# A change to a kernel

A Trainium2 kernel in raw Bass for eight cores. Each change is traced through the code before it is run; then its result is given, and at the end why.

## The inputs

From the reference program:

~~~python
kernel_name = 'mk_seq_postln_d1_jaxref_1024_cd1a77'
~~~

The reference program's inputs, by name, type and shape, before any split over the cores:

~~~text
L0_attn_x: float32 [16, 2048, 1024]
L0_attn_w_qkv: float32 [1024, 3072]
L0_attn_w_out: float32 [2048, 1024]
L0_attn_alpha: float32 [16]
L0_attn_beta: float32 [16]
L0_ffn_w_gate: int32 [3072, 1024]
L0_ffn_w_up: int32 [3072, 1024]
L0_ffn_w_down: int32 [1024, 3072]
~~~

## The kernel

This version passes the check below. Parts that the changes do not touch are left out, as marked.

~~~python
import numpy as np
import ml_dtypes
from contextlib import ExitStack
import concourse.bass as bass
import concourse.mybir as mybir
from concourse.bass_utils import run_bass_kernel_spmd
F32 = mybir.dt.float32
BF16 = mybir.dt.bfloat16
I32 = mybir.dt.int32
AF = mybir.ActivationFunctionType
OP = mybir.AluOpType
NCORE = 8
SEQ = 2
T = 2048
DM = 1024
NH = 16
ST = 512
NST = T // ST
NCH = ST // 128
NJ = DM // 128
NU = 3072 // 128
NCK = NU // 2
NPR = NJ // 2
NSG = SEQ * NST
NR = 6
W_STEPS = 2 * NJ
N_STEPS = NU
NSTEP = NSG * W_STEPS + (NSG - 1) * N_STEPS
S127_2 = float(np.float32(1.0) / (np.float32(127.0) * np.float32(127.0)))
INV_EPS = 1.0e6
CV = {
# ... lines 32 to 38 left out
PE_PRO = ("k0 q0 v0 k1 den0.0 den0.1 q1 v1 k2 den1.0 den1.1 q2 v2 tx0 tx1 k3 "
          "den2.0 den2.1 q3 v3 tx2 tx3 den3.0 den3.1 wp0.5")
PE_CY = ("k0 w0 v0 w1 q0 ty0 ty1 n0.0 den0.0 n0.1 den0.1 ty2 ty3 k1 n1.0 n1.1 v1 q1 "
# ... lines 42 to 44 left out
ACT_PRO = ("cq0 cq1 ek0 cq2 cq3 eq0 cq4 rc0.0 rc0.1 ek1 cq5 cq6 eq1 cq7 "
           "rc1.0 rc1.1 ek2 cq8 cq9 eq2 ex0 ex1 cq10 rc2.0 rc2.1 ek3 cq11 eq3 "
           "ex2 ex3 cwp0 "
           "cwp1 rc3.0 rc3.1 cwp2 cwp3 cwp4 cwp5")
ACT_CY = ("ek0 cwo6 cwo7 sqa0 eq0 sqa1 ey0 ey1 rc0.0 rc0.1 ey2 ey3 ek1 sqb0 eq1 sqb1 "
# ... lines 50 to 52 left out
DVE_PRO = ("kphi0 sk0.0 sk0.1 qphi0 dr0.0 dr0.1 kv0 sv0.0 sv0.1 stc0 nu0.0 "
# ... lines 54 to 58 left out
DVE_CY = ("kphi0 sk0.0 sk0.1 z0.0 z0.1 z0.2 z0.3 kv0 sv0.0 sv0.1 z1.0 z1.1 "
# ... lines 60 to 67 left out
PE_END = ("w0 w1 n0.0 n0.1 n1.0 n1.1 g0 g1 g2 g3 g4 g5 g6 g7 g8 g9 g10 g11 "
          "g12 g13 g14 g15 g16 g17 g18 g19 g20 g21 g22 g23 f0 f1 f2 f3")
ACT_END = ("sqa0 sqa1 s0 s1 sqb0 s2 sqb1 s3 s4 s5 s6 s7 s8 s9 s10 s11 s12 s13 "
           "s14 s15 s16 s17 s18 s19 s20 s21 s22 s23 fsq0 fsq1 fsq2 fsq3")
DVE_END = ("z0.0 z0.1 z0.2 z0.3 z1.0 z1.1 nma0 z1.2 z1.3 nma1 y0 y1 r0.0 r0.1 "
# ... lines 73 to 76 left out
FROM_NEXT = ("k", "v", "q", "den", "ek", "eq", "rc", "kphi", "sk", "kv", "sv",
             "qphi", "dr", "stc", "nu", "of", "cq", "cwp", "wp", "tx",
             "ex")
FROM_LAST = ("n", "r", "nmb", "sqb", "o")
def steps(pro, cyc, end):
    for cy in range(-1, NSG):
        for tok in (pro if cy < 0 else cyc if cy + 1 < NSG else end).split():
            kind = tok.rstrip("0123456789.")
            nums = tok[len(kind):].split(".")
            sg = cy
            if kind in FROM_NEXT:
                sg = cy + 1
            elif kind in FROM_LAST:
                sg = cy - 1
            if 0 <= sg < NSG:
                yield kind, sg, int(nums[0]), int(nums[-1])
def w_step(sg, h2, j):
    return (0 if sg == 0 else W_STEPS + 40 * (sg - 1)) + h2 * NJ + j
def n_step(sg, h2, m):
    return W_STEPS + 40 * sg + (W_STEPS if sg + 1 < NSG else 0) + h2 * NCK + m
def ring_source(n):
    if n < W_STEPS:
        return "w", 0, n // NJ, n % NJ
    sg, r = divmod(n - W_STEPS, 40)
    if sg + 1 < NSG:
        if r < W_STEPS:
            return "w", sg + 1, r // NJ, r % NJ
        r -= W_STEPS
    return "n", sg, r // NCK, r % NCK
def g_last(m):
    return 1 if m % 3 == 2 else 0
def u_last(m):
    return 2 + m % 3
def d_last(i):
    return 2 + i // 2 % 3
def gu_cast(kind, M):
    last = g_last if kind == "g" else u_last
    return M // NCK <= last(M % NCK)
def gu_stored(kind, M):
    last = g_last if kind == "g" else u_last
    return M // NCK == last(M % NCK)
def is_cast(n):
    kind, sg, h2, i = ring_source(n)
    return sg == 0 if kind == "w" else sg <= d_last(h2 * NCK + i)
def is_stored(n):
    kind, sg, h2, i = ring_source(n)
    return sg == (0 if kind == "w" else d_last(h2 * NCK + i))
def ring_loads(n):
    return sum(not is_cast(k) for k in range(n % NR, n + 1, NR))
def gu_loads(kind, M):
    return sum(not gu_cast(kind, k) for k in range(M % 3, M + 1, 3))
def gu_tiles(M):
    for kind in "gu":
        if gu_cast(kind, M):
            yield kind, M, 0
            yield kind, M, 1
def pool_tiles():
    for M in range(3):
        yield from gu_tiles(M)
    for sg in range(NSG):
        for M in range(NCK * sg + 3, min(NCK * sg + 15, NCK * NSG)):
            yield from gu_tiles(M)
        for i in range(N_STEPS):
            if sg <= d_last(i):
                yield "d", sg, i
TILES = list(pool_tiles())
TILE_NO = {t: n for n, t in enumerate(TILES)}
def build_nc():
    nc = bass.Bass("TRN2", target_bir_lowering=False,
                   dynamic_dma_scratch_size=8192)
    x_in = nc.dram_tensor("x", [SEQ, T, DM], F32, kind="ExternalInput").ap()
    wq_in = nc.dram_tensor("wq", [12, 128, 2048], F32,
                           kind="ExternalInput").ap()
    wo_in = nc.dram_tensor("wo", [W_STEPS, 128, 1024], F32,
                           kind="ExternalInput").ap()
    wg_in = nc.dram_tensor("wg", [NCK, 128, 2048], I32,
                           kind="ExternalInput").ap()
    wu_in = nc.dram_tensor("wu", [NCK, 128, 2048], I32,
                           kind="ExternalInput").ap()
    wd_in = nc.dram_tensor("wd", [N_STEPS, 128, 1024], I32,
                           kind="ExternalInput").ap()
    ab_in = nc.dram_tensor("ab", [1, 2 * NH], F32, kind="ExternalInput").ap()
    cv_in = nc.dram_tensor("cv", [128, 8], F32, kind="ExternalInput").ap()
    ident_in = nc.dram_tensor("ident", [128, 128], BF16,
                              kind="ExternalInput").ap()
    bones_in = nc.dram_tensor("bones", [128, 128], BF16,
                              kind="ExternalInput").ap()
    ones1_in = nc.dram_tensor("ones1", [1, 128], F32, kind="ExternalInput").ap()
    out_d = nc.dram_tensor("out", [SEQ, T, DM], F32, kind="ExternalOutput").ap()
    wq_s = nc.dram_tensor("wq_s", [12, 128, 2048], BF16, kind="Internal").ap()
    wg_s = nc.dram_tensor("wg_s", [NCK, 128, 2048], BF16, kind="Internal").ap()
    wu_s = nc.dram_tensor("wu_s", [NCK, 128, 2048], BF16, kind="Internal").ap()
    wo_s = nc.dram_tensor("wo_s", [W_STEPS, 128, 1024], BF16,
                          kind="Internal").ap()
    wd_s = nc.dram_tensor("wd_s", [N_STEPS, 128, 1024], BF16,
# ... lines 172 to 174 left out
    def sb(name, cols, dt, parts=128):
        return e(nc.sbuf_tensor(name, [parts, cols], dt))
# ... lines 177 to 185 left out
    wq_buf = sb("wq_buf", 3 * 2048, BF16)
    wg_buf = sb("wg_buf", 3 * 2048, BF16)
    wu_buf = sb("wu_buf", 3 * 2048, BF16)
    ring = sb("ring", NR * 1024, BF16)
    xT = sb("xT", NJ * ST, BF16)
    work = sb("work", NCH * DM, F32)
# ... lines 192 to 199 left out
    y1T = sb("y1T", NJ * ST, BF16)
    xy = [sb(f"xy{i}", NCH * DM, BF16) for i in range(3)]
    sgb = [sb(f"sgb{i}", ST, BF16) for i in range(4)]
    hbuf = sb("hbuf", NU * ST, BF16)
    junk = sb("junk", DM, BF16)
    pst = sb("pst", 4 * 1024, I32)
    stat = sb("stat", 48, F32)
    for name, (idx, val) in CV.items():
        nc.const_aps.register(F32, val, cv_sb[:, idx:idx + 1])
    A_ps = e(nc.psum_tensor("A_ps", [128, 1024], F32))
    B_ps = e(nc.psum_tensor("B_ps", [128, 1024], F32))
    C_ps = e(nc.psum_tensor("C_ps", [128, 1024], F32))
    D_ps = e(nc.psum_tensor("D_ps", [128, 1024], F32))
    def bank(c):
        return (C_ps, D_ps)[c // 2][:, (c % 2) * 512:(c % 2) * 512 + 512]
    def w_bank(sg, h2, c):
        if sg == NSG - 1 and h2 == 1:
            return f_bank(c // 2, c % 2)
        return bank(c)
    def n_bank(sg, h2, c):
        return w_bank(sg + 1, h2, c)
    def f_bank(c, h2):
        return (A_ps, B_ps, C_ps, D_ps)[c][:, h2 * 512:h2 * 512 + 512]
    def f_tile(i):
        if i < 8:
            return pst[:, i * 512:i * 512 + 512].bitcast(BF16)
        if i < 16:
            return runs[:, (i - 8) * 512:(i - 8) * 512 + 512].bitcast(BF16)
        if i < 22:
            return wq_buf[:, (i - 16) * 1024:(i - 16) * 1024 + 1024]
        return ebuf[:, (i - 22) * 512:(i - 22) * 512 + 512].bitcast(BF16)
    def t_bank(c):
        return bank(c).bitcast(BF16).rearrange("p (j t) -> p j t", j=NJ)
    def t_cols(dst, c):
        return dst.ap().rearrange("p (j t) -> p j t", j=NJ)[
            :, :, c * 128:(c + 1) * 128]
    def sem(name):
        return e(nc.semaphore(name))
    s_const = sem("s_const")
    s_x0 = [sem(f"s_x0{i}") for i in range(NCH)]
    s_ast = [sem(f"s_ast{i}") for i in range(3)]
    s_pst = [sem(f"s_pst{i}") for i in range(4)]
# ... lines 242 to 244 left out
    s_wq = [sem(f"s_wq{i}") for i in range(3)]
    s_wg = [sem(f"s_wg{i}") for i in range(3)]
    s_wu = [sem(f"s_wu{i}") for i in range(3)]
    s_ring = [sem(f"s_ring{i}") for i in range(NR)]
    s_out = sem("s_out")
    s_wdl = sem("s_wdl")
    s_fin = sem("s_fin")
    st_wq = [sem(f"st_wq{i}") for i in range(12)]
    st_wo = [sem(f"st_wo{i}") for i in range(8)]
    st_wg = [sem(f"st_wg{i}") for i in range(12)]
    st_wu = [sem(f"st_wu{i}") for i in range(12)]
    st_wd = [sem(f"st_wd{i}") for i in range(N_STEPS)]
    p_bc = sem("p_bc")
    p_tx = sem("p_tx")
    p_ty = sem("p_ty")
    p_k = sem("p_k")
    p_v = sem("p_v")
    p_q = sem("p_q")
    p_den = sem("p_den")
    p_ring = sem("p_ring")
    p_g = sem("p_g")
    p_u = sem("p_u")
    p_f = sem("p_f")
    g_cast = sem("g_cast")
    a_cast = sem("a_cast")
# ... lines 270 to 281 left out
    v_x0 = sem("v_x0")
    v_ex = sem("v_ex")
# ... lines 284 to 287 left out
    v_q = sem("v_q")
# ... lines 289 to 301 left out
    def cvap(name, parts=128):
        return cv_sb[0:parts, CV[name][0]:CV[name][0] + 1]
    def ast(i):
        return hbuf[:, i % 3 * 4096:i % 3 * 4096 + 4096].bitcast(F32)
    def ring_stored(eng, n):
        kind, sg, h2, i = ring_source(n)
        if is_stored(n) and kind == "w":
            eng.wait_ge(st_wo[(h2 * NJ + i) // 2], 16)
        elif is_stored(n):
            eng.wait_ge(st_wd[h2 * NCK + i], 16)
    def x_t(sg):
        return xT if sg else y1T
    def two(ap):
        return ap.rearrange("p (o t) -> p o t", o=2)
    def q_twice(a, jj):
        return qb[a % 2][:, jj * 512:(jj + 1) * 512].rearrange(
            "p (o t) -> p o t", o=1).broadcast_to([128, 2, 512])
    def ks_runs(jj):
        return runs[:, jj * 2048 + 1024:jj * 2048 + 2048]
    def kv_runs(jj):
        return runs[:, jj * 2048:jj * 2048 + 1024]
    block = e(nc.Block())
    @block.sync
    def _(s):
        for dst, src in ((cv_sb, cv_in), (bones_sb, bones_in),
                         (ident_sb, ident_in), (ones1_sb, ones1_in), (ab_sb, ab_in)):
            s.dma_start(out=dst[:], in_=src).then_inc(s_const, 16)
        def stage_a(i):
            if i >= 3:
                s.wait_ge(a_cast, i - 2)
            for half in range(2):
                src = (wq_in[i][:, half * 1024:half * 1024 + 1024] if i < 12
                       else wo_in[2 * (i - 12) + half])
                s.dma_start(out=ast(i)[:, half * 1024:half * 1024 + 1024],
                            in_=src).then_inc(s_ast[i % 3], 16)
        def stage_p(n):
            if n >= len(TILES):
                return
            if n >= 4:
                s.wait_ge(g_cast, n - 3)
            kind, M, a = TILES[n]
            if kind == "d":
                src = wd_in[a]
            else:
                src = (wg_in if kind == "g" else wu_in)[M % NCK][
                    :, a * 1024:a * 1024 + 1024]
            s.dma_start(out=pst[:, n % 4 * 1024:n % 4 * 1024 + 1024],
                        in_=src).then_inc(s_pst[n % 4], 16)
        def fill_a(i):
            s.wait_ge(a_cast, i + 1)
            if i < 12:
                t = i % 3
                s.dma_start(out=wq_s[i],
                            in_=wq_buf[:, t * 2048:(t + 1) * 2048]).then_inc(
                                st_wq[i], 16)
            else:
                n = 2 * (i - 12)
                s.dma_start(
                    out=wo_s[n:n + 2].rearrange("s p f -> p s f"),
                    in_=ring[:, n % NR * 1024:(n % NR + 2) * 1024].rearrange(
                        "p (s f) -> p s f", s=2)).then_inc(st_wo[n // 2], 16)
            if i + 3 < 20:
                stage_a(i + 3)
        def fill_p(n):
            s.wait_ge(g_cast, n + 1)
            stage_p(n + 4)
        def x_transpose(sg):
            s.wait_ge(s_xbf[sg], 64)
            s.wait_ge(p_q, 4 * sg)
            for c in range(NCH):
                s.dma_start(
                    out=t_cols(xT, c),
                    in_=xy[sg % 3][:, c * DM:(c + 1) * DM].rearrange(
                        "p (j f) -> p j f", j=NJ),
                    transpose=True).then_inc(s_xt, 16)
        def y1_transpose(sg):
            for c in range(NCH):
                s.wait_ge(v_y1, sg * 4 + c + 1)
                s.wait_ge(p_u, NU * sg)
                s.dma_start(
                    out=t_cols(y1T, c),
                    in_=xy[sg % 3][:, c * DM:(c + 1) * DM].rearrange(
                        "p (j f) -> p j f", j=NJ),
                    transpose=True).then_inc(s_yt, 16)
        def load_wq(idx, t):
            i = 3 * (idx % NPR) + t
            s.wait_ge(st_wq[i], 16)
            s.wait_ge((p_k, p_q, p_v)[t], idx)
            s.dma_start(out=wq_buf[:, t * 2048:(t + 1) * 2048],
                        in_=wq_s[i]).then_inc(s_wq[t], 16)
        def load_gu(M):
            sg, m = divmod(M, NCK)
            slot = M % 3
            for kind, buf, src, st, used, done in (
                    ("g", wg_buf, wg_s, st_wg, p_g, s_wg),
                    ("u", wu_buf, wu_s, st_wu, p_u, s_wu)):
                here = buf[:, slot * 2048:(slot + 1) * 2048]
                if gu_cast(kind, M):
                    for a in range(2):
                        fill_p(TILE_NO[kind, M, a])
                    if gu_stored(kind, M):
                        s.dma_start(out=src[m], in_=here).then_inc(st[m], 16)
                else:
                    s.wait_ge(st[m], 16)
                    if gu_stored(kind, M - 3):
                        s.wait_ge(st[(M - 3) % NCK], 16)
                    s.wait_ge(used, 2 * (M - 2))
                    s.dma_start(out=here, in_=src[m]).then_inc(done[slot], 16)
        def load_ring(n):
            kind, sg, h2, i = ring_source(n)
            here = ring[:, n % NR * 1024:(n % NR + 1) * 1024]
            if kind == "w":
                i += h2 * NJ
                if sg == 0:
                    if i % 2 == 1:
                        fill_a(12 + n // 2)
                    return
                s.wait_ge(st_wo[i // 2], 16)
            else:
                i += h2 * NCK
                if sg <= d_last(i):
                    fill_p(TILE_NO["d", sg, i])
                    if sg == d_last(i):
                        s.dma_start(out=wd_s[i], in_=here).then_inc(
                            st_wd[i], 16)
                    return
                s.wait_ge(st_wd[i], 16)
            s.wait_ge(p_ring, n - NR + 1)
            ring_stored(s, n - NR)
            s.dma_start(out=here, in_=(wo_s if kind == "w" else wd_s)[i]
                        ).then_inc(s_ring[n % NR], 16)
        def load_f(i):
            if i == 0:
                s.wait_ge(g_cast, len(TILES))
            elif i == 8:
                s.wait_ge(v_of, 2 * NPR * NSG)
            elif i == 16:
                for used in (p_k, p_q, p_v):
                    s.wait_ge(used, NPR * NSG)
            elif i == 22:
                s.wait_ge(v_q, NPR * NSG)
            s.wait_ge(st_wd[i], 16)
            s.dma_start(out=f_tile(i), in_=wd_s[i]).then_inc(s_wdl, 16)
        def store_last(c):
            r0 = (NST - 1) * ST + c * 128
            s.wait_ge(v_o, 4 * (NSG - 1) + c + 1)
            s.dma_start(out=out_d[SEQ - 1, r0:r0 + 128, :],
                        in_=work[:, c * DM:(c + 1) * DM]).then_inc(s_fin, 16)
        stage_a(0)
        for c in range(NCH):
            s.dma_start(out=work[:, c * DM:(c + 1) * DM],
                        in_=x_in[0, c * 128:c * 128 + 128, :]).then_inc(
                            s_x0[c], 16)
        stage_a(1)
        stage_a(2)
        for i in range(9):
            fill_a(i)
        for i in range(9, 13):
            fill_a(i)
        load_wq(NPR, 0)
        fill_a(13)
        load_wq(NPR, 1)
        load_wq(NPR, 2)
        for n in range(4):
            stage_p(n)
        for i in range(14, 18):
            fill_a(i)
        load_gu(0)
        load_gu(1)
        for kind, sg, a, b in steps("", PE_CY, PE_END):
# ... lines 472 to 489 left out
            elif kind == "g" and a % 2 == 1:
                M = sg * NCK + a // 2 + 3
# ... lines 492 to 500 left out
    def _(g):
        def cast_x(sg):
            sq, st = divmod(sg, NST)
            if sg >= 3:
                g.wait_ge(v_r2, 8 * (sg - 2))
            for c in range(NCH):
                r0 = st * ST + c * 128
                g.dma_start(out=xy[sg % 3][:, c * DM:(c + 1) * DM],
                            in_=x_in[sq, r0:r0 + 128, :]).then_inc(
                                s_xbf[sg], 16)
        def cast(n, dst):
            g.wait_ge(s_pst[n % 4], 16 * (n // 4 + 1))
            g.tensor_copy(dst, pst[:, n % 4 * 1024:n % 4 * 1024 + 1024]
                          ).then_inc(g_cast, 1)
        def cast_gu(M):
            for kind, _, a in gu_tiles(M):
                used, st, buf = ((p_g, st_wg, wg_buf) if kind == "g"
                                 else (p_u, st_wu, wu_buf))
                if M >= 3:
                    g.wait_ge(used, 2 * (M - 2))
                    if gu_stored(kind, M - 3):
                        g.wait_ge(st[(M - 3) % NCK], 16)
                o = M % 3 * 2048 + a * 1024
                cast(TILE_NO[kind, M, a], buf[:, o:o + 1024])
        def cast_d(sg, i):
            n = n_step(sg, 0, 0) + i
            g.wait_ge(p_ring, n - NR + 1)
            ring_stored(g, n - NR)
            cast(TILE_NO["d", sg, i],
                 ring[:, n % NR * 1024:(n % NR + 1) * 1024])
        def store_out(sg):
            sq, st = divmod(sg, NST)
            for c in range(NCH):
                r0 = st * ST + c * 128
                g.wait_ge(v_o, 4 * sg + c + 1)
                g.dma_start(out=out_d[sq, r0:r0 + 128, :],
                            in_=work[:, c * DM:(c + 1) * DM]).then_inc(
                                s_out, 16)
        g.wait_ge(v_q, 2)
        cast_x(1)
        for M in range(3):
            cast_gu(M)
        for sg in range(NSG):
            for M in range(NCK * sg + 3, min(NCK * sg + 15, NCK * NSG)):
                cast_gu(M)
                if sg == 0 and M == 5:
                    cast_x(2)
                if sg and M == NCK * sg + 4:
                    store_out(sg - 1)
                    if sg + 2 < NSG:
                        cast_x(sg + 2)
            for i in range(N_STEPS):
                if sg <= d_last(i):
                    cast_d(sg, i)
        g.wait_ge(s_out, 64 * (NSG - 1))
    @block.tensor
    def _(t):
# ... lines 558 to 561 left out
        def qkv_group(sg, slot, ps):
            for sub in range(2):
                woff = slot * 2048 + sub * 1024
                for ki in range(NJ):
                    m = t.matmul(
                        ps[:, sub * 512:sub * 512 + 512],
                        wq_buf[:, woff + ki * 128:woff + (ki + 1) * 128],
                        x_t(sg)[:, ki * ST:(ki + 1) * ST],
                        start=(ki == 0), stop=(ki == NJ - 1))
            return m
        def transposes(src, c, done):
            for j in range(NJ):
                m = t.transpose(t_bank(c)[:, j, :],
                                src[:, c * DM + j * 128:c * DM + j * 128 + 128],
                                ident_sb[:])
            m.then_inc(done, 1)
        def wq_ready(idx, slot):
            if idx < NPR:
                t.wait_ge(a_cast, 3 * idx + slot + 1)
            else:
                t.wait_ge(s_wq[slot], 16 * (idx - 3))
        def ring_ready(n):
            if n < W_STEPS:
                t.wait_ge(a_cast, 12 + n // 2 + 1)
            elif is_cast(n):
                _, sg, h2, i = ring_source(n)
                t.wait_ge(g_cast, TILE_NO["d", sg, h2 * NCK + i] + 1)
            else:
                t.wait_ge(s_ring[n % NR], 16 * ring_loads(n))
        def unit(wbuf, U, ps):
            woff = (U // 2 % 3) * 2048 + U % 2 * 1024
            for ki in range(NJ):
                m = t.matmul(
                    ps[:, U % 2 * 512:U % 2 * 512 + 512],
                    wbuf[:, woff + ki * 128:woff + (ki + 1) * 128],
                    y1T[:, ki * ST:(ki + 1) * ST],
                    start=(ki == 0), stop=(ki == NJ - 1))
            return m
        for c in range(NCH):
            t.wait_ge(v_x0, c + 1)
            transposes(xy[0], c, p_tx)
        n_kv = n_den = 0
        for kind, sg, a, b in steps(PE_PRO, PE_CY, PE_END):
            idx = sg * NPR + a
            if kind == "k":
# ... lines 607 to 616 left out
                wq_ready(idx, 0)
                qkv_group(sg, 0, A_ps).then_inc(p_k, 1)
            elif kind == "v":
                if idx:
# ... lines 621 to 623 left out
                wq_ready(idx, 2)
                qkv_group(sg, 2, B_ps).then_inc(p_v, 1)
                n_kv += 1
            elif kind == "q":
                t.wait_ge(a_k, idx + 1)
                wq_ready(idx, 1)
                qkv_group(sg, 1, A_ps).then_inc(p_q, 1)
            elif kind == "den":
                t.wait_ge(v_dr, 2 * idx + b + 1)
# ... lines 633 to 650 left out
            elif kind in ("w", "wp"):
# ... lines 652 to 656 left out
                for j in js:
                    n = w_step(sg, h2, j)
                    ring_ready(n)
# ... lines 660 to 685 left out
            elif kind == "n":
                for k in range(6 * b, 6 * b + 6):
                    n = n_step(sg, a, k)
                    ring_ready(n)
# ... lines 690 to 708 left out
            elif kind == "g":
                U = sg * NU + a
                M = U // 2
# ... lines 712 to 720 left out
                if gu_cast("g", M):
                    t.wait_ge(g_cast, TILE_NO["g", M, 1] + 1)
                else:
                    t.wait_ge(s_wg[M % 3], 16 * gu_loads("g", M))
                unit(wg_buf, U, C_ps).then_inc(p_g, 1)
                if a >= 2:
                    t.wait_ge(v_h, U - 1)
                elif sg:
                    t.wait_ge(v_r2, r_done + 2)
                if gu_cast("u", M):
                    t.wait_ge(g_cast, TILE_NO["u", M, 1] + 1)
                else:
                    t.wait_ge(s_wu[M % 3], 16 * gu_loads("u", M))
                unit(wu_buf, U, D_ps).then_inc(p_u, 1)
            elif kind == "f":
                if a == 0:
# ... lines 737 to 753 left out
    def _(s):
# ... lines 755 to 760 left out
        def cast(i, dst):
            s.wait_ge(s_ast[i % 3], 32 * (i // 3 + 1))
            s.activation(dst, ast(i), AF.Copy).then_inc(a_cast, 1)
        n_sq = n_lnv = 0
        for kind, sg, a, b in steps(ACT_PRO, ACT_CY, ACT_END):
            idx = sg * NPR + a
            n = 2 * idx + b
            if kind == "cq":
                pr, t = divmod(a, 3)
                if pr:
                    s.wait_ge((p_k, p_q, p_v)[t], pr)
                    s.wait_ge(st_wq[a - 3], 16)
                cast(a, wq_buf[:, t * 2048:(t + 1) * 2048])
            elif kind == "cwp" or (kind == "cwo" and sg == 0):
                n0 = 2 * a
                if n0 >= NR:
                    s.wait_ge(p_ring, n0 + 2 - NR)
                    s.wait_ge(st_wo[a - 3], 16)
                cast(12 + a, ring[:, n0 % NR * 1024:(n0 % NR + 2) * 1024])
            elif kind == "ex":
                s.wait_ge(p_tx, NCH + a + 1)
                s.activation(t_cols(xT, a), t_bank(a), AF.Copy).then_inc(
                    a_ex, 1)
# ... lines 784 to 854 left out
            elif kind == "s":
                U = sg * NU + a
# ... lines 857 to 863 left out
    def _(v):
# ... lines 865 to 869 left out
        for c in range(NCH + 1):
            if c < NCH:
                v.wait_ge(s_x0[c], 16)
                v.tensor_copy(xy[0][:, c * DM:(c + 1) * DM],
                              work[:, c * DM:(c + 1) * DM]).then_inc(v_x0, 1)
            if c:
                v.wait_ge(p_tx, c)
                v.tensor_copy(t_cols(y1T, c - 1), t_bank(c - 1)).then_inc(
                    v_ex, 1)
# ... lines 879 to 887 left out
        def scans(sg, a, jj, src, dst, kd):
            j = 2 * a + jj
            for dec in range(2):
                sidx = j * 4 + kd * 2 + dec
                v.tensor_tensor_scan(
                    dst[:, dec * 512:(dec + 1) * 512],
                    dcols_sb[:, dec * 8 + j:dec * 8 + j + 1]
                    .broadcast_to([128, 512]),
                    src[:, jj * 512:(jj + 1) * 512],
                    0.0 if sg % NST == 0 else states_sb[:, sidx:sidx + 1],
                    OP.mult, OP.add).then_inc(v_scan, 1)
        n_add = 0
        for kind, sg, a, b in steps(DVE_PRO, DVE_CY, DVE_END):
# ... lines 901 to 953 left out
            elif kind == "z":
                if b == 0:
                    v.wait_ge(p_ring, w_step(sg, a, NJ - 1) + 1)
                    if sg == 0:
                        v.wait_ge(v_x0, NCH)
# ... lines 959 to 988 left out
            elif kind == "h":
                U = sg * NU + a
# ... lines 991 to 1049 left out
    def tile_kmaj(w, t):
        return (w[:, t * 128:(t + 1) * 128].reshape(NJ, 128, 128)
                .transpose(1, 0, 2).reshape(128, NJ * 128))
    wq = np.empty((12, 128, 2048), dtype=np.float32)
    for pr in range(NPR):
# ... lines 1055 to 1059 left out
    for h2 in range(2):
# ... lines 1061 to 1075 left out
    for h2 in range(2):
# ... lines 1077 to 1094 left out
    for name, (idx, val) in CV.items():
# ... lines 1096 to 1110 left out
def kernel(L0_attn_x, L0_attn_w_qkv, L0_attn_w_out, L0_attn_alpha,
           L0_attn_beta, L0_ffn_w_gate, L0_ffn_w_up, L0_ffn_w_down):
    in_maps = make_inputs(L0_attn_x, L0_attn_w_qkv, L0_attn_w_out,
                          L0_attn_alpha, L0_attn_beta, L0_ffn_w_gate,
                          L0_ffn_w_up, L0_ffn_w_down)
    nc = build_nc()
    res = run_bass_kernel_spmd(nc, in_maps, core_ids=list(range(NCORE)))
    out = np.concatenate(
        [np.asarray(r["out"], dtype=np.float32) for r in res.results], axis=0)
    return out.reshape(16, T, DM)
~~~

## The check

Each version is built for the chip and then run in the instruction-level simulator with its race detector on. The run must end, and the outputs must be finite and agree with the reference within bounds. A version can fail by a data race, a semaphore race, a deadlock, NaN or inf, wrong values, a read of memory that it has not written, or a refusal by the build. The simulator fills memory that was never written with NaN and refuses most reads of bytes that still belong to an earlier tile.

## Change 1, to the kernel above

~~~diff
--- before.py
+++ after.py
@@ -42,11 +42,9 @@
          "g0 g1 den1.0 g2 den1.1 g3 k2 g4 g5 v2 g6 g7 q2 g8 g9 g10 den2.0 "
          "k3 g11 den2.1 g12 v3 g13 g14 q3 g15 g16 g17 den3.0 g18 den3.1 "
          "g19 g20 g21 g22 g23")
-ACT_PRO = ("cq0 cq1 ek0 cq2 cq3 eq0 cq4 rc0.0 rc0.1 ek1 cq5 cq6 eq1 cq7 "
-           "rc1.0 rc1.1 ek2 cq8 cq9 eq2 ex0 ex1 cq10 rc2.0 rc2.1 ek3 cq11 eq3 "
-           "ex2 ex3 cwp0 "
-           "cwp1 rc3.0 rc3.1 cwp2 cwp3 cwp4 cwp5")
-ACT_CY = ("ek0 cwo6 cwo7 sqa0 eq0 sqa1 ey0 ey1 rc0.0 rc0.1 ey2 ey3 ek1 sqb0 eq1 sqb1 "
+ACT_PRO = ("ek0 eq0 rc0.0 rc0.1 ek1 eq1 rc1.0 rc1.1 ek2 eq2 ex0 ex1 "
+           "rc2.0 rc2.1 ek3 eq3 ex2 ex3 rc3.0 rc3.1")
+ACT_CY = ("ek0 sqa0 eq0 sqa1 ey0 ey1 rc0.0 rc0.1 ey2 ey3 ek1 sqb0 eq1 sqb1 "
           "s0 s1 rc1.0 s2 rc1.1 s3 ek2 s4 s5 s6 s7 eq2 s8 s9 s10 rc2.0 ek3 "
           "s11 rc2.1 s12 s13 s14 eq3 s15 s16 s17 rc3.0 s18 rc3.1 "
           "s19 s20 s21 s22 s23")
@@ -75,7 +73,7 @@
            "h23 fr0.0 fr0.1 fnm0 fr1.0 fr1.1 fnm1 fo0 fr2.0 fr2.1 fnm2 fo1 "
            "fr3.0 fr3.1 fnm3 fo2 fo3")
 FROM_NEXT = ("k", "v", "q", "den", "ek", "eq", "rc", "kphi", "sk", "kv", "sv",
-             "qphi", "dr", "stc", "nu", "of", "cq", "cwp", "wp", "tx",
+             "qphi", "dr", "stc", "nu", "of", "wp", "tx",
              "ex")
 FROM_LAST = ("n", "r", "nmb", "sqb", "o")
 def steps(pro, cyc, end):
@@ -122,25 +120,18 @@
     kind, sg, h2, i = ring_source(n)
     return sg == (0 if kind == "w" else d_last(h2 * NCK + i))
 def ring_loads(n):
-    return sum(not is_cast(k) for k in range(n % NR, n + 1, NR))
+    return 16 * sum(is_cast(k) == is_cast(n) for k in range(n % NR, n + 1, NR))
 def gu_loads(kind, M):
-    return sum(not gu_cast(kind, k) for k in range(M % 3, M + 1, 3))
-def gu_tiles(M):
-    for kind in "gu":
-        if gu_cast(kind, M):
-            yield kind, M, 0
-            yield kind, M, 1
-def pool_tiles():
-    for M in range(3):
-        yield from gu_tiles(M)
-    for sg in range(NSG):
-        for M in range(NCK * sg + 3, min(NCK * sg + 15, NCK * NSG)):
-            yield from gu_tiles(M)
-        for i in range(N_STEPS):
-            if sg <= d_last(i):
-                yield "d", sg, i
-TILES = list(pool_tiles())
-TILE_NO = {t: n for n, t in enumerate(TILES)}
+    return 16 * sum(gu_cast(kind, k) == gu_cast(kind, M)
+                    for k in range(M % 3, M + 1, 3))
+def gu_stores(kind, M):
+    return 16 * sum(gu_stored(kind, k) for k in range(M % 3, M + 1, 3))
+def store_head(n):
+    return n - n % 2 if ring_source(n)[0] == "w" else n
+def ring_stores(n):
+    n = store_head(n)
+    return 16 * sum(is_stored(k) and store_head(k) == k
+                    for k in range(n % NR, n + 1, NR))
 def build_nc():
     nc = bass.Bass("TRN2", target_bir_lowering=False,
                    dynamic_dma_scratch_size=8192)
@@ -202,7 +193,7 @@
     sgb = [sb(f"sgb{i}", ST, BF16) for i in range(4)]
     hbuf = sb("hbuf", NU * ST, BF16)
     junk = sb("junk", DM, BF16)
-    pst = sb("pst", 4 * 1024, I32)
+    fbuf = sb("fbuf", 8 * 1024, BF16)
     stat = sb("stat", 48, F32)
     for name, (idx, val) in CV.items():
         nc.const_aps.register(F32, val, cv_sb[:, idx:idx + 1])
@@ -222,7 +213,7 @@
         return (A_ps, B_ps, C_ps, D_ps)[c][:, h2 * 512:h2 * 512 + 512]
     def f_tile(i):
         if i < 8:
-            return pst[:, i * 512:i * 512 + 512].bitcast(BF16)
+            return fbuf[:, i * 1024:i * 1024 + 1024]
         if i < 16:
             return runs[:, (i - 8) * 512:(i - 8) * 512 + 512].bitcast(BF16)
         if i < 22:
@@ -237,8 +228,6 @@
         return e(nc.semaphore(name))
     s_const = sem("s_const")
     s_x0 = [sem(f"s_x0{i}") for i in range(NCH)]
-    s_ast = [sem(f"s_ast{i}") for i in range(3)]
-    s_pst = [sem(f"s_pst{i}") for i in range(4)]
     s_xbf = [sem(f"s_xbf{i}") for i in range(NSG)]
     s_xt = sem("s_xt")
     s_yt = sem("s_yt")
@@ -246,14 +235,17 @@
     s_wg = [sem(f"s_wg{i}") for i in range(3)]
     s_wu = [sem(f"s_wu{i}") for i in range(3)]
     s_ring = [sem(f"s_ring{i}") for i in range(NR)]
+    c_wq = [sem(f"c_wq{i}") for i in range(3)]
+    c_wg = [sem(f"c_wg{i}") for i in range(3)]
+    c_wu = [sem(f"c_wu{i}") for i in range(3)]
+    c_ring = [sem(f"c_ring{i}") for i in range(NR)]
     s_out = sem("s_out")
     s_wdl = sem("s_wdl")
     s_fin = sem("s_fin")
-    st_wq = [sem(f"st_wq{i}") for i in range(12)]
-    st_wo = [sem(f"st_wo{i}") for i in range(8)]
-    st_wg = [sem(f"st_wg{i}") for i in range(12)]
-    st_wu = [sem(f"st_wu{i}") for i in range(12)]
-    st_wd = [sem(f"st_wd{i}") for i in range(N_STEPS)]
+    st_wq = [sem(f"st_wq{i}") for i in range(3)]
+    st_wg = [sem(f"st_wg{i}") for i in range(3)]
+    st_wu = [sem(f"st_wu{i}") for i in range(3)]
+    st_ring = [sem(f"st_ring{i}") for i in range(NR)]
     p_bc = sem("p_bc")
     p_tx = sem("p_tx")
     p_ty = sem("p_ty")
@@ -265,8 +257,6 @@
     p_g = sem("p_g")
     p_u = sem("p_u")
     p_f = sem("p_f")
-    g_cast = sem("g_cast")
-    a_cast = sem("a_cast")
     a_ex = sem("a_ex")
     a_ey = sem("a_ey")
     a_dec = sem("a_dec")
@@ -279,7 +269,6 @@
     a_lnv = sem("a_lnv")
     a_rsta = sem("a_rsta")
     a_rstb = sem("a_rstb")
-    v_x0 = sem("v_x0")
     v_ex = sem("v_ex")
     v_dec = sem("v_dec")
     v_dc = sem("v_dc")
@@ -301,14 +290,32 @@
     v_o = sem("v_o")
     def cvap(name, parts=128):
         return cv_sb[0:parts, CV[name][0]:CV[name][0] + 1]
-    def ast(i):
-        return hbuf[:, i % 3 * 4096:i % 3 * 4096 + 4096].bitcast(F32)
+    def ring_landed(eng, n):
+        eng.wait_ge((c_ring if is_cast(n) else s_ring)[n % NR], ring_loads(n))
+    def gu_landed(eng, kind, M):
+        if kind == "g":
+            done = c_wg if gu_cast(kind, M) else s_wg
+        else:
+            done = c_wu if gu_cast(kind, M) else s_wu
+        eng.wait_ge(done[M % 3], gu_loads(kind, M))
+    def wq_landed(eng, idx, t):
+        if idx < NPR:
+            eng.wait_ge(c_wq[t], 16 * (idx + 1))
+        else:
+            eng.wait_ge(s_wq[t], 16 * (idx - 3))
+    def wq_stored(eng, i):
+        eng.wait_ge(st_wq[i % 3], 16 * (i // 3 + 1))
+    def gu_kept(eng, kind, m):
+        M = (g_last(m) if kind == "g" else u_last(m)) * NCK + m
+        eng.wait_ge((st_wg if kind == "g" else st_wu)[m % 3],
+                    gu_stores(kind, M))
     def ring_stored(eng, n):
-        kind, sg, h2, i = ring_source(n)
-        if is_stored(n) and kind == "w":
-            eng.wait_ge(st_wo[(h2 * NJ + i) // 2], 16)
-        elif is_stored(n):
-            eng.wait_ge(st_wd[h2 * NCK + i], 16)
+        if is_stored(n):
+            eng.wait_ge(st_ring[store_head(n) % NR], ring_stores(n))
+    def wo_kept(eng, i):
+        ring_stored(eng, w_step(0, i // NJ, i % NJ))
+    def wd_kept(eng, i):
+        ring_stored(eng, n_step(d_last(i), i // NCK, i % NCK))
     def x_t(sg):
         return xT if sg else y1T
     def two(ap):
@@ -326,45 +333,18 @@
         for dst, src in ((cv_sb, cv_in), (bones_sb, bones_in),
                          (ident_sb, ident_in), (ones1_sb, ones1_in), (ab_sb, ab_in)):
             s.dma_start(out=dst[:], in_=src).then_inc(s_const, 16)
-        def stage_a(i):
-            if i >= 3:
-                s.wait_ge(a_cast, i - 2)
-            for half in range(2):
-                src = (wq_in[i][:, half * 1024:half * 1024 + 1024] if i < 12
-                       else wo_in[2 * (i - 12) + half])
-                s.dma_start(out=ast(i)[:, half * 1024:half * 1024 + 1024],
-                            in_=src).then_inc(s_ast[i % 3], 16)
-        def stage_p(n):
-            if n >= len(TILES):
-                return
-            if n >= 4:
-                s.wait_ge(g_cast, n - 3)
-            kind, M, a = TILES[n]
-            if kind == "d":
-                src = wd_in[a]
-            else:
-                src = (wg_in if kind == "g" else wu_in)[M % NCK][
-                    :, a * 1024:a * 1024 + 1024]
-            s.dma_start(out=pst[:, n % 4 * 1024:n % 4 * 1024 + 1024],
-                        in_=src).then_inc(s_pst[n % 4], 16)
-        def fill_a(i):
-            s.wait_ge(a_cast, i + 1)
-            if i < 12:
-                t = i % 3
-                s.dma_start(out=wq_s[i],
-                            in_=wq_buf[:, t * 2048:(t + 1) * 2048]).then_inc(
-                                st_wq[i], 16)
-            else:
-                n = 2 * (i - 12)
-                s.dma_start(
-                    out=wo_s[n:n + 2].rearrange("s p f -> p s f"),
-                    in_=ring[:, n % NR * 1024:(n % NR + 2) * 1024].rearrange(
-                        "p (s f) -> p s f", s=2)).then_inc(st_wo[n // 2], 16)
-            if i + 3 < 20:
-                stage_a(i + 3)
-        def fill_p(n):
-            s.wait_ge(g_cast, n + 1)
-            stage_p(n + 4)
+        def store_wq(i):
+            wq_landed(s, i // 3, i % 3)
+            s.dma_start(out=wq_s[i],
+                        in_=wq_buf[:, i % 3 * 2048:(i % 3 + 1) * 2048]).then_inc(
+                            st_wq[i % 3], 16)
+        def store_wo(n):
+            for k in (n, n + 1):
+                ring_landed(s, k)
+            s.dma_start(
+                out=wo_s[n:n + 2].rearrange("s p f -> p s f"),
+                in_=ring[:, n % NR * 1024:(n % NR + 2) * 1024].rearrange(
+                    "p (s f) -> p s f", s=2)).then_inc(st_ring[n % NR], 16)
         def x_transpose(sg):
             s.wait_ge(s_xbf[sg], 64)
             s.wait_ge(p_q, 4 * sg)
@@ -385,7 +365,9 @@
                     transpose=True).then_inc(s_yt, 16)
         def load_wq(idx, t):
             i = 3 * (idx % NPR) + t
-            s.wait_ge(st_wq[i], 16)
+            wq_stored(s, i)
+            if idx == NPR:
+                wq_stored(s, 9 + t)
             s.wait_ge((p_k, p_q, p_v)[t], idx)
             s.dma_start(out=wq_buf[:, t * 2048:(t + 1) * 2048],
                         in_=wq_s[i]).then_inc(s_wq[t], 16)
@@ -397,14 +379,13 @@
                     ("u", wu_buf, wu_s, st_wu, p_u, s_wu)):
                 here = buf[:, slot * 2048:(slot + 1) * 2048]
                 if gu_cast(kind, M):
-                    for a in range(2):
-                        fill_p(TILE_NO[kind, M, a])
                     if gu_stored(kind, M):
-                        s.dma_start(out=src[m], in_=here).then_inc(st[m], 16)
+                        gu_landed(s, kind, M)
+                        s.dma_start(out=src[m], in_=here).then_inc(st[slot], 16)
                 else:
-                    s.wait_ge(st[m], 16)
+                    gu_kept(s, kind, m)
                     if gu_stored(kind, M - 3):
-                        s.wait_ge(st[(M - 3) % NCK], 16)
+                        gu_kept(s, kind, (M - 3) % NCK)
                     s.wait_ge(used, 2 * (M - 2))
                     s.dma_start(out=here, in_=src[m]).then_inc(done[slot], 16)
         def load_ring(n):
@@ -414,58 +395,43 @@
                 i += h2 * NJ
                 if sg == 0:
                     if i % 2 == 1:
-                        fill_a(12 + n // 2)
+                        store_wo(n - 1)
                     return
-                s.wait_ge(st_wo[i // 2], 16)
+                wo_kept(s, i)
             else:
                 i += h2 * NCK
                 if sg <= d_last(i):
-                    fill_p(TILE_NO["d", sg, i])
                     if sg == d_last(i):
+                        ring_landed(s, n)
                         s.dma_start(out=wd_s[i], in_=here).then_inc(
-                            st_wd[i], 16)
+                            st_ring[n % NR], 16)
                     return
-                s.wait_ge(st_wd[i], 16)
+                wd_kept(s, i)
             s.wait_ge(p_ring, n - NR + 1)
             ring_stored(s, n - NR)
             s.dma_start(out=here, in_=(wo_s if kind == "w" else wd_s)[i]
                         ).then_inc(s_ring[n % NR], 16)
         def load_f(i):
-            if i == 0:
-                s.wait_ge(g_cast, len(TILES))
-            elif i == 8:
+            if i == 8:
                 s.wait_ge(v_of, 2 * NPR * NSG)
             elif i == 16:
                 for used in (p_k, p_q, p_v):
                     s.wait_ge(used, NPR * NSG)
             elif i == 22:
                 s.wait_ge(v_q, NPR * NSG)
-            s.wait_ge(st_wd[i], 16)
+            wd_kept(s, i)
             s.dma_start(out=f_tile(i), in_=wd_s[i]).then_inc(s_wdl, 16)
         def store_last(c):
             r0 = (NST - 1) * ST + c * 128
             s.wait_ge(v_o, 4 * (NSG - 1) + c + 1)
             s.dma_start(out=out_d[SEQ - 1, r0:r0 + 128, :],
                         in_=work[:, c * DM:(c + 1) * DM]).then_inc(s_fin, 16)
-        stage_a(0)
-        for c in range(NCH):
-            s.dma_start(out=work[:, c * DM:(c + 1) * DM],
-                        in_=x_in[0, c * 128:c * 128 + 128, :]).then_inc(
-                            s_x0[c], 16)
-        stage_a(1)
-        stage_a(2)
-        for i in range(9):
-            fill_a(i)
-        for i in range(9, 13):
-            fill_a(i)
-        load_wq(NPR, 0)
-        fill_a(13)
-        load_wq(NPR, 1)
-        load_wq(NPR, 2)
-        for n in range(4):
-            stage_p(n)
-        for i in range(14, 18):
-            fill_a(i)
+        for i in range(12):
+            store_wq(i)
+        for t in range(3):
+            load_wq(NPR, t)
+        for n in range(0, 2 * NR, 2):
+            store_wo(n)
         load_gu(0)
         load_gu(1)
         for kind, sg, a, b in steps("", PE_CY, PE_END):
@@ -508,26 +474,41 @@
                 g.dma_start(out=xy[sg % 3][:, c * DM:(c + 1) * DM],
                             in_=x_in[sq, r0:r0 + 128, :]).then_inc(
                                 s_xbf[sg], 16)
-        def cast(n, dst):
-            g.wait_ge(s_pst[n % 4], 16 * (n // 4 + 1))
-            g.tensor_copy(dst, pst[:, n % 4 * 1024:n % 4 * 1024 + 1024]
-                          ).then_inc(g_cast, 1)
+        def cast_x0():
+            for c in range(NCH):
+                g.dma_start(out=xy[0][:, c * DM:(c + 1) * DM],
+                            in_=x_in[0, c * 128:c * 128 + 128, :]).then_inc(
+                                s_x0[c], 16)
+        def cast_wq(i):
+            pr, t = divmod(i, 3)
+            if pr:
+                g.wait_ge((p_k, p_q, p_v)[t], pr)
+                wq_stored(g, i - 3)
+            g.dma_start(out=wq_buf[:, t * 2048:(t + 1) * 2048],
+                        in_=wq_in[i]).then_inc(c_wq[t], 16)
         def cast_gu(M):
-            for kind, _, a in gu_tiles(M):
-                used, st, buf = ((p_g, st_wg, wg_buf) if kind == "g"
-                                 else (p_u, st_wu, wu_buf))
+            slot = M % 3
+            for kind, buf, src, used, done in (
+                    ("g", wg_buf, wg_in, p_g, c_wg),
+                    ("u", wu_buf, wu_in, p_u, c_wu)):
+                if not gu_cast(kind, M):
+                    continue
                 if M >= 3:
                     g.wait_ge(used, 2 * (M - 2))
                     if gu_stored(kind, M - 3):
-                        g.wait_ge(st[(M - 3) % NCK], 16)
-                o = M % 3 * 2048 + a * 1024
-                cast(TILE_NO[kind, M, a], buf[:, o:o + 1024])
-        def cast_d(sg, i):
-            n = n_step(sg, 0, 0) + i
-            g.wait_ge(p_ring, n - NR + 1)
-            ring_stored(g, n - NR)
-            cast(TILE_NO["d", sg, i],
-                 ring[:, n % NR * 1024:(n % NR + 1) * 1024])
+                        gu_kept(g, kind, (M - 3) % NCK)
+                g.dma_start(out=buf[:, slot * 2048:(slot + 1) * 2048],
+                            in_=src[M % NCK]).then_inc(done[slot], 16)
+        def cast_ring(n):
+            if not is_cast(n):
+                return
+            kind, sg, h2, i = ring_source(n)
+            if n >= NR:
+                g.wait_ge(p_ring, n - NR + 1)
+                ring_stored(g, n - NR)
+            src = wo_in[h2 * NJ + i] if kind == "w" else wd_in[h2 * NCK + i]
+            g.dma_start(out=ring[:, n % NR * 1024:(n % NR + 1) * 1024],
+                        in_=src).then_inc(c_ring[n % NR], 16)
         def store_out(sg):
             sq, st = divmod(sg, NST)
             for c in range(NCH):
@@ -536,22 +517,38 @@
                 g.dma_start(out=out_d[sq, r0:r0 + 128, :],
                             in_=work[:, c * DM:(c + 1) * DM]).then_inc(
                                 s_out, 16)
-        g.wait_ge(v_q, 2)
+        cast_x0()
+        for i in range(6):
+            cast_wq(i)
         cast_x(1)
+        for i in range(6, 9):
+            cast_wq(i)
+        for n in range(NR):
+            cast_ring(n)
+        for i in range(9, 12):
+            cast_wq(i)
         for M in range(3):
             cast_gu(M)
-        for sg in range(NSG):
-            for M in range(NCK * sg + 3, min(NCK * sg + 15, NCK * NSG)):
-                cast_gu(M)
-                if sg == 0 and M == 5:
+        for n in range(NR, 2 * NR):
+            cast_ring(n)
+        for kind, sg, a, b in steps("", PE_CY, PE_END):
+            if kind == "w":
+                for j in range(6 if sg == 0 and a == 0 else 0, NJ):
+                    cast_ring(w_step(sg, a, j) + NR)
+            elif kind == "n":
+                for m in range(6 * b, 6 * b + 6):
+                    if n_step(sg, a, m) + NR < NSTEP:
+                        cast_ring(n_step(sg, a, m) + NR)
+            elif kind == "g" and a % 2 == 1:
+                M = sg * NCK + a // 2 + 3
+                if M < NSG * NCK:
+                    cast_gu(M)
+                if sg == 0 and a == 5:
                     cast_x(2)
-                if sg and M == NCK * sg + 4:
+                if sg and a == 3:
                     store_out(sg - 1)
                     if sg + 2 < NSG:
                         cast_x(sg + 2)
-            for i in range(N_STEPS):
-                if sg <= d_last(i):
-                    cast_d(sg, i)
         g.wait_ge(s_out, 64 * (NSG - 1))
     @block.tensor
     def _(t):
@@ -575,19 +572,6 @@
                                 src[:, c * DM + j * 128:c * DM + j * 128 + 128],
                                 ident_sb[:])
             m.then_inc(done, 1)
-        def wq_ready(idx, slot):
-            if idx < NPR:
-                t.wait_ge(a_cast, 3 * idx + slot + 1)
-            else:
-                t.wait_ge(s_wq[slot], 16 * (idx - 3))
-        def ring_ready(n):
-            if n < W_STEPS:
-                t.wait_ge(a_cast, 12 + n // 2 + 1)
-            elif is_cast(n):
-                _, sg, h2, i = ring_source(n)
-                t.wait_ge(g_cast, TILE_NO["d", sg, h2 * NCK + i] + 1)
-            else:
-                t.wait_ge(s_ring[n % NR], 16 * ring_loads(n))
         def unit(wbuf, U, ps):
             woff = (U // 2 % 3) * 2048 + U % 2 * 1024
             for ki in range(NJ):
@@ -598,7 +582,7 @@
                     start=(ki == 0), stop=(ki == NJ - 1))
             return m
         for c in range(NCH):
-            t.wait_ge(v_x0, c + 1)
+            t.wait_ge(s_x0[c], 16)
             transposes(xy[0], c, p_tx)
         n_kv = n_den = 0
         for kind, sg, a, b in steps(PE_PRO, PE_CY, PE_END):
@@ -614,19 +598,19 @@
                     t.wait_ge(v_dc, 1)
                 else:
                     t.wait_ge(a_q, idx)
-                wq_ready(idx, 0)
+                wq_landed(t, idx, 0)
                 qkv_group(sg, 0, A_ps).then_inc(p_k, 1)
             elif kind == "v":
                 if idx:
                     t.wait_ge(v_kv, idx)
                 if n_den:
                     t.wait_ge(a_ln, n_den)
-                wq_ready(idx, 2)
+                wq_landed(t, idx, 2)
                 qkv_group(sg, 2, B_ps).then_inc(p_v, 1)
                 n_kv += 1
             elif kind == "q":
                 t.wait_ge(a_k, idx + 1)
-                wq_ready(idx, 1)
+                wq_landed(t, idx, 1)
                 qkv_group(sg, 1, A_ps).then_inc(p_q, 1)
             elif kind == "den":
                 t.wait_ge(v_dr, 2 * idx + b + 1)
@@ -656,7 +640,7 @@
                     js = range(6, NJ)
                 for j in js:
                     n = w_step(sg, h2, j)
-                    ring_ready(n)
+                    ring_landed(t, n)
                     if h2 == 0:
                         t.wait_ge(v_of, 8 * sg + j + 1)
                     for dec in range(2):
@@ -686,7 +670,7 @@
             elif kind == "n":
                 for k in range(6 * b, 6 * b + 6):
                     n = n_step(sg, a, k)
-                    ring_ready(n)
+                    ring_landed(t, n)
                     for half in range(2):
                         kt = 2 * k + half
                         for c in range(NCH):
@@ -718,19 +702,13 @@
                     t.wait_ge(a_sil, U - 1)
                 elif sg:
                     t.wait_ge(v_r2, r_done)
-                if gu_cast("g", M):
-                    t.wait_ge(g_cast, TILE_NO["g", M, 1] + 1)
-                else:
-                    t.wait_ge(s_wg[M % 3], 16 * gu_loads("g", M))
+                gu_landed(t, "g", M)
                 unit(wg_buf, U, C_ps).then_inc(p_g, 1)
                 if a >= 2:
                     t.wait_ge(v_h, U - 1)
                 elif sg:
                     t.wait_ge(v_r2, r_done + 2)
-                if gu_cast("u", M):
-                    t.wait_ge(g_cast, TILE_NO["u", M, 1] + 1)
-                else:
-                    t.wait_ge(s_wu[M % 3], 16 * gu_loads("u", M))
+                gu_landed(t, "u", M)
                 unit(wu_buf, U, D_ps).then_inc(p_u, 1)
             elif kind == "f":
                 if a == 0:
@@ -758,26 +736,11 @@
         s.activation(dtmp_sb[:], dtmp_sb[:], AF.Relu,
                      bias=cvap("neg_eps8", 1)).then_inc(a_dec, 1)
         s.activation(ebuf[0:1, 0:2 * NH], ab_sb[:], AF.Exp).then_inc(a_dec, 1)
-        def cast(i, dst):
-            s.wait_ge(s_ast[i % 3], 32 * (i // 3 + 1))
-            s.activation(dst, ast(i), AF.Copy).then_inc(a_cast, 1)
         n_sq = n_lnv = 0
         for kind, sg, a, b in steps(ACT_PRO, ACT_CY, ACT_END):
             idx = sg * NPR + a
             n = 2 * idx + b
-            if kind == "cq":
-                pr, t = divmod(a, 3)
-                if pr:
-                    s.wait_ge((p_k, p_q, p_v)[t], pr)
-                    s.wait_ge(st_wq[a - 3], 16)
-                cast(a, wq_buf[:, t * 2048:(t + 1) * 2048])
-            elif kind == "cwp" or (kind == "cwo" and sg == 0):
-                n0 = 2 * a
-                if n0 >= NR:
-                    s.wait_ge(p_ring, n0 + 2 - NR)
-                    s.wait_ge(st_wo[a - 3], 16)
-                cast(12 + a, ring[:, n0 % NR * 1024:(n0 % NR + 2) * 1024])
-            elif kind == "ex":
+            if kind == "ex":
                 s.wait_ge(p_tx, NCH + a + 1)
                 s.activation(t_cols(xT, a), t_bank(a), AF.Copy).then_inc(
                     a_ex, 1)
@@ -867,15 +830,9 @@
                         OP.add).then_inc(v_dec, 1)
         v.wait_ge(p_bc, 1)
         v.tensor_copy(dbc_sb[:], A_ps[:, 0:2 * NH]).then_inc(v_dc, 1)
-        for c in range(NCH + 1):
-            if c < NCH:
-                v.wait_ge(s_x0[c], 16)
-                v.tensor_copy(xy[0][:, c * DM:(c + 1) * DM],
-                              work[:, c * DM:(c + 1) * DM]).then_inc(v_x0, 1)
-            if c:
-                v.wait_ge(p_tx, c)
-                v.tensor_copy(t_cols(y1T, c - 1), t_bank(c - 1)).then_inc(
-                    v_ex, 1)
+        for c in range(NCH):
+            v.wait_ge(p_tx, c + 1)
+            v.tensor_copy(t_cols(y1T, c), t_bank(c)).then_inc(v_ex, 1)
         v.wait_ge(v_dc, 1)
         for dec in range(2):
             for hd in range(2):
@@ -955,7 +912,8 @@
                 if b == 0:
                     v.wait_ge(p_ring, w_step(sg, a, NJ - 1) + 1)
                     if sg == 0:
-                        v.wait_ge(v_x0, NCH)
+                        for c in range(NCH):
+                            v.wait_ge(s_x0[c], 16)
                     else:
                         v.wait_ge(s_xbf[sg], 64)
                     if sg > 1:
~~~

### Trace

1. The diff, in order.
- ACT_PRO and ACT_CY lose `cq*`, `cwp*` and `cwo*`; FROM_NEXT loses `cq`, `cwp`.
- `ring_loads` and `gu_loads` become per-slot sums times 16. The pool tile list goes; `gu_stores`, `store_head` and `ring_stores` arrive.
- `pst` (4*1024 I32, 16 KiB) becomes `fbuf` (8*1024 BF16, 16 KiB), used by `f_tile` 0..7.
- `s_ast`, `s_pst`, `g_cast`, `a_cast` and `v_x0` go; `c_wq/c_wg/c_wu/c_ring` come. The `st_*` arrays shrink to one per slot (3, 3, 3, 6).
- Helpers `ring_landed`, `gu_landed`, `wq_landed`, `*_stored` and `*_kept` are added.
- Sync loses staging; stores wait on landing. `x` no longer goes into `work`.
- GpSimd issues casting DMAs straight into `xy[0]`, `wq_buf`, `ring`, `wg_buf` and `wu_buf`, following PE_CY.
- PE waits, the ACT casts, the DVE copy of x and the `z` wait change accordingly.

2. Legality. The new DMAs cast F32 to BF16 or I32 to BF16 and are all issued as `g.dma_start`. The Trainium skill's DMA page ties cast during DMA to GpSimd, which is met. Shapes match: `wq_in[i]` is [128,2048] into 2048 columns, `wo_in[..]` and `wd_in[..]` are [128,1024] into 1024 columns, and `wg_in[m]` is 2048 wide. Integer weights fit bf16 if within int8 magnitude; make_inputs is partly left out. Space is unchanged at 16384 bytes, and semaphores fall in number.

3. `x` start. Does anything still need x in `work`? The removed DVE copy read `work` into `xy[0]`; now `cast_x0` writes `xy[0]` and PE waits `t.wait_ge(s_x0[c], 16)`. One DMA per semaphore, so 16 means landed. DVE `z` for sg 0 waits all four `s_x0`, so its read of `xy[0]` is ordered directly. The next write to `xy[0]` is `cast_x(3)`, behind `v_r2 >= 8`. `y1T` is still copied from `t_bank(c)` after `p_tx >= c+1`.
The removed `g.wait_ge(v_q, 2)` preceded `cast_x(1)` into `xy[1]`, whose first printed writer this is; nothing earlier holds those bytes.

4. wq slots. cast_wq(0) increments `c_wq[0]` to 16; PE k0 and store_wq(0) wait 16. cast_wq(3) waits `p_k >= 1` and `st_wq[0] >= 16`, then `c_wq[0]` reaches 32. Can cast 3 fill the count for cast 0? No, because it is issued after a store that itself waited on 16. For i=9 the same gives 64. Likewise store_wq(3) follows a landing that followed store 0, so two stores never share `st_wq[0]` in flight. load_wq(4,0) waits `st_wq[0] >= 16`, then `>= 64` through `wq_stored(s, 9 + t)`, plus `p_k >= 4`. That last one covers the read of the slot by store 9. Closed.

5. Ring counts. For n=0, 6, 12 in slot 0, `ring_loads` gives 16, 32, 48 on `c_ring[0]`. n=18 is `w` of sg 1, not cast, so its count on `s_ring[0]` is 16. A middle case: n=32 gives `n`, sg 0, i=0, which is cast; slot 2 had 2, 8, 14 cast and 20, 26 loaded, so the wait is 64 on `c_ring[2]`. The cast increments are exactly 2, 8, 14, 32. Agreement.
Does every cast get issued? 0..5 and 6..11 come before the loop. `w0` of sg 0 gives 12, 13; `w1` gives 14..21, of which 16..21 return. Cycle 1: w steps 16..31 give 22..37, n steps 32..55 give 38..61. The last: w_step(7,..) is 256..271, giving 262..277; n_step(6,..) is 272..295, guarded by `< NSTEP` = 128+168 = 296. No gap and no repeat.

6. Ring reuse. cast_ring(n) waits `p_ring >= n-5`, so the matmul of step n-6 has finished, and `ring_stored(n-6)`. For n=7, n-6=1 has head 0, so `st_ring[0] >= 16`: the pair store of slots 0 and 1. For n=13, head of 7 is 6: `st_ring[0] >= 32`. n=19 is a sync load and waits head 12: 48. Does slot 1 miscount its own later stores? `store_head(k) == k` rejects 1, 7, 13, so `st_ring[1]` counts only wd stores. Two stores on one `st_ring` are separated, because the next occupant waits for the earlier store before it lands. wd stores at sg = d_last(i) use the same rule, and `wd_kept` names that very step. Closed.

7. gate/up slots. `g_last` is 0, 0, 1 by slot. Slot 0: M=0, 3, 6, 9 stored, so `gu_stores` gives 16, 32, 48, 64. M=12 is loaded: it waits `gu_kept(0)`, then `gu_kept(9)` = 64, then `p_g >= 20`. Slot 2: M=2..11 cast but not stored, M=14..23 stored, counts 16..64. cast_gu(17) waits gu_kept for m=2, giving M=14: right. For up, slot 2 casts through sg 4 and `u_last` matches. Cast M waits `p_g`/`p_u >= 2*(M-2)`, the two units of M-3. PE waited on that slot's landing first, so `c_wg` increments cannot overlap. load_gu(2) stores nothing at sg 0, so its place in the left-out sync lines does not matter to a store.

8. Does GpSimd stall in a circle? cast_wq(3..8) need only prologue q/k/v. cast_wq(9..11) need pair 2, before `wp0.5`. cast_ring(6..11) need `p_ring` up to 6, which `wp0.5` supplies with steps 0..5 whose casts were issued earlier. They also need store_wo(0,2,4). Sync reaches those after store_wq(11) and load_wq(4,t), which need `p_q`, `p_k`, `p_v >= 4`, all before `wp0.5` on PE. Then store_wo(6) needs casts 6 and 7, which need only store 0. No circle.

9. Cycle 0: cast 12 needs `p_ring >= 7` from w0 and store_wo(6). Casts 14, 15 need `p_ring` 9, 10, from w1's first two steps, whose tiles 8 and 9 are already in. In cycle sg, w1's casts supply n_step(sg-1,0,0..5) before `n0.0`, and n casts wait only on steps just run. At g1, cast_gu(sg*12+3) waits `p_g`/`p_u` for units 0 and 1. At g3 `store_out(sg-1)` waits `v_o`, after cast M=12sg+4, with d casts of sg-1 already issued. This keeps the same order among these jobs as the removed loop, so units through 9 remain available to PE. DVE_CY's place for `o` is partly left out.

10. ACT and the end. Removing the casts takes only waits tied to `p_ring` and `st_*`, which now sit on GpSimd. `hbuf` loses its staging use, so `h` gains no hazard. `fbuf` has no writer other than load_f, so dropping the `g_cast` wait leaves no access to order; `wd_kept` orders the DRAM read. `runs`, `wq_buf` and `ebuf` keep their waits.

11. Queue volume. More software-generated DMAs may be outstanding at once: about six ring, three wq and six gate/up. Each moves 128 rows; the Trainium skill's hang page warns of too many descriptors in the Pool carveout, with `dynamic_dma_scratch_size=8192`. The skill gives no count at which several in-flight DMAs fail, and no printed line shows a refusal. It stays a residual risk.

12. Weighing. No count disagrees and every reused slot has both its reader's wait and its store's wait. The riskiest new access is the cast into an odd ring slot whose bytes a pair store is reading; `store_head` in `ring_stored` closes it. The forecast is a version that runs to the end with right values, the open doubt being descriptor volume and left-out schedule lines.

Verdict before the run: it passes the check (chance of passing: 77 in 100).

### Result

The version passed the check. It also gave the right result on a Trainium2 chip.

## Why change 1 passed

A near version deadlocked:

~~~text
DeadlockException: Deadlock detected!
simulate(): machine quiescent with 5 timeline(s) still parked — deadlock:
  Core 0: PL waits for SP, SP waits for PL.
  Core 0: PL is stuck at I-1648 (EventSemaphore, just before kernel.py:510): st_ring0 (Sem157) is 16 and must be >= 32. SP I-105 (DMACopy, kernel.py:344) would add 16, but comes 2 instructions after I-103, where SP is stuck.
  Core 0: SP is stuck at I-103 (EventSemaphore, just before kernel.py:344): c_ring0 (Sem139) is 32 and must be >= 48. PL I-1649 (DMACopy, kernel.py:510) would add 16, but comes 1 instruction after I-1648, where PL is stuck; 16 more instructions would add to it.
[cut]
~~~

From that version to this one:

~~~diff
--- before.py
+++ after.py
@@ -431,5 +431,5 @@
         for t in range(3):
             load_wq(NPR, t)
-        for n in range(0, NR, 2):
+        for n in range(0, 2 * NR, 2):
             store_wo(n)
         load_gu(0)
@@ -530,7 +530,9 @@
         for M in range(3):
             cast_gu(M)
+        for n in range(NR, 2 * NR):
+            cast_ring(n)
         for kind, sg, a, b in steps("", PE_CY, PE_END):
             if kind == "w":
-                for j in range(NJ):
+                for j in range(6 if sg == 0 and a == 0 else 0, NJ):
                     cast_ring(w_step(sg, a, j) + NR)
             elif kind == "n":
~~~

The order could most easily have broken at the pair stores of ring steps 6 to 11. `cast_ring(12)` refills slot 0 and waits `ring_stored(g, 6)`, which is `st_ring[0]` at 32: store 0 and store 6. Store 6 comes only from `for n in range(0, 2 * NR, 2)`, which issues the pairs 0, 2, 4, 6, 8 and 10 on Sync before its main loop. The kernel before the change did this with `fill_a(12)` to `fill_a(17)`.

The near version stopped at `range(0, NR, 2)`, so pairs 6, 8 and 10 were never stored before Sync went on. Its message fits: Pool waits `st_ring0` at 32 and finds 16 (store 0 alone). Sync waits `c_ring0` at 48 and finds 32 (casts 0 and 6), which is the wait of `store_wo(12)`. Pool's cast 12 would supply it, one instruction after Pool's stuck wait. The Sync loop lines that skip to step 12 are left out, but `ring_loads` gives 48 on `c_ring[0]` for step 12 alone, so the message itself places Sync there.

The other changed lines issue casts 6 to 11 before the loop instead of in the first `w0`. Pool's sequence 6 to 13 is the same either way. The rule comes from the code and the message: a wait on a cumulative count needs its increment issued before any instruction on its queue that waits for what the waiter has yet to issue.

The trace in hindsight. Step 8 decided it, with step 9's "store_wo(6)" as what cast 12 needs.

False words:
- Step 3, "The next write to `xy[0]` is `cast_x(3)`": `y1_transpose` reads `xy[sg % 3]` after `v_y1`, so left-out DVE lines very likely write `y1` there first.
- Step 4, "That last one covers the read of the slot by store 9": the last wait named is `p_k >= 4`, which covers the matmuls' read; the wait at 64 covers store 9.
- Step 8, "cast_wq(3..8) need only prologue q/k/v": they also wait `wq_stored(g, i - 3)`, stores 0 to 5.
- Step 8, "which need only store 0": casts 6 and 7 also wait `p_ring` at 1 and 2, as that step said earlier.
- Step 9, "n casts wait only on steps just run": they also wait `ring_stored(g, n - NR)` where step n-6 was stored.
- Step 10, "only waits tied to `p_ring` and `st_*`": the removed ACT casts also waited on `s_ast` and on `p_k`, `p_q` or `p_v`.

None of these opens a circle. Steps 7, 9 and 12 touch left-out schedule lines, step 2 left-out `make_inputs`; step 11's outstanding count is an estimate. The passes in the simulator and on the chip settle step 11's descriptor doubt for this program.

To carry over. When per-tile semaphores become cumulative per-slot counts and stores are re-listed by hand, check that every store a refill counts on is issued, and before any instruction on its queue that waits for that refill.
